# A change to a kernel

A Trainium2 kernel in raw Bass. Each change is traced through the code before it is run; then its result is given, and at the end why.

## The inputs

From the reference program:

~~~python
kernel_name = 'mk_adaln_ffn_d2_seqx_r8_230b3b'
~~~

The reference program's inputs, by name, type and shape:

~~~text
x: float32 [8, 256, 128]
itok_B_0_2: int32 [8]
itok_B_0_8: int32 [8]
L0_cond_W1: float32 [128, 32]
L0_cond_b1: float32 [32]
L0_cond_v: float32 [32]
L0_ffn_gate_weight: float32 [8, 128]
L0_ffn_w1: float32 [8, 512, 128]
L0_ffn_b1: float32 [8, 512]
L0_ffn_w2: float32 [8, 128, 512]
L0_ffn_b2: float32 [8, 128]
L1_cond_W1: float32 [10, 128, 32]
L1_cond_b1: float32 [10, 32]
L1_cond_W2: float32 [10, 32, 128]
L1_cond_b2: float32 [10, 128]
L1_cond_gamma: float32 [10, 128]
L1_cond_beta: float32 [10, 128]
L1_ffn_gate_w: float32 [128, 8]
L1_ffn_w1: float32 [8, 128, 512]
L1_ffn_b1: float32 [8, 512]
L1_ffn_w2: float32 [8, 512, 128]
L1_ffn_b2: float32 [8, 128]
L1_ffn_gamma: float32 [128]
L1_ffn_beta: float32 [128]
~~~

## The kernel

This version passes the check below. Parts that the changes do not touch are left out, as marked.

~~~python
import numpy as np
import concourse.bass as bass
from concourse import mybir
from contextlib import ExitStack
F32 = mybir.dt.float32
F32R = mybir.dt.float32r
BF16 = mybir.dt.bfloat16
F16 = mybir.dt.float16
I32 = mybir.dt.int32
U32 = mybir.dt.uint32
ACT = mybir.ActivationFunctionType
ALU = mybir.AluOpType
AX = mybir.AxisListType
B, S, D, E, H, A = 8, 256, 128, 8, 512, 32
N = B * S
NT = N // 128
# ... lines 17 to 19 left out
BIG = 1.0e30
# ... lines 21 to 32 left out
AT = {
# ... lines 34 to 66 left out
    "add": 1.5,
# ... lines 68 to 96 left out
    "rank": 17.2, "e": 16.4, "w": 20.6, "x2T": 16.9, "x2a": 17.2, "cT": 24.5, "scatter": 2.0,
}
PLACE = [LATE, MID, MID, {"s1": 5.5, "s2": 7.5, "n2a": 10.2, "lg": 17.6, "d": 17.2, "top": 17.8, "e": 19.0, "w": 21.5}]
def step_order():
    out = []
    for p in range(2):
        out += [(0, e, g, e) for g in range(GA) for e in (2 * p, 2 * p + 1)]
    out += [(0, e, g, e) for g in range(GA) for e in range(4, 8)]
    out += [(0, e, 3, e) for e in range(4, 8)]
    out += [(0, e, 3, e) for e in range(4)]
    out += [(1, e, 3, None) for e in range(E)]
    return out
KEPT = 1.8
W16 = 3.7
WARM = [52, 14, 10, 62]
SHARE, SHARE0, SHARE1 = 0.75, 1.0, 1.0
def build_adaln_ffn(nc, t, out):
    STEPS = step_order()
    NS0 = 32
    US = 4 * NS0
    UD = US + 2 * NTL
    UNITS = [("dense", s, c) for s in range(NS0) for c in range(4)]
    UNITS += [("tile", i, h) for i in range(NTL) for h in range(2)]
    UNITS += [("dense", s, c) for s in range(NS0, NS0 + E) for c in range(4)]
    SPL0 = [c for c in range(4) if c not in FULL[0]]
    NF = len(FULL[0])
    NU = len(UNITS)
    def unit0(s):
        return 4 * s if s < NS0 else UD + 4 * (s - NS0)
    RES = [("dense", s) for s in range(NS0)] + [("tile", i) for i in range(NTL)] + [("dense", s) for s in range(NS0, NS0 + E)]
    res_of = {x: q for q, x in enumerate(RES)}
    def last_unit(q):
        kind, v = RES[q]
        return unit0(v) + 3 if kind == "dense" else US + 2 * v + 1
    with ExitStack() as ctx:
        def sb(name, shape, dt=F32):
            return ctx.enter_context(nc.sbuf_tensor(name, shape, dt))
        def sem(name):
            return ctx.enter_context(nc.semaphore(name))
        scr = [nc.dram_tensor(f"gates{i}", [NT, E, 128], F32, kind="Internal").ap() for i in range(2)]
        acc = sb("acc", [128, N])
        first = sb("first", [128, E * 1024])
        w16 = first[:, :].bitcast(F16)
        ysv = first[:, 0:ND * 512].rearrange("p (s n) -> p s n", n=512)
        attn = first[:, 0:512]
        xtm = first[:, N:N + NT * (D + 1)].rearrange("p (t d) -> p t d", t=NT)
        f1 = N + NT * (D + 1)
        ETa = first[:, f1:f1 + 8 * S].rearrange("p (k s) -> p k s", k=4)
        ident = sb("ident", [128, 128])
        identb = sb("identb", [128, 128], BF16)
# ... lines 147 to 153 stand in the diff
        b1c, vc, vm = cst[:, 0:1], cst[:, 1:2], cst[:, 2:2 + 2 * B]
        vz = sb("vz", [128, 2 * B])
# ... lines 156 to 162 stand in the diff
        suf = first[0:B, f0 + 2 * S + 2:f0 + 3 * S + 4]
        cl = first[0:B, f0 + 3 * S + 4:f0 + 4 * S + 4]
        mrow = first[0:B, f0 + 4 * S + 4:f0 + 5 * S + 4]
        scol = sb("scol", [128, NT])
        rr = sb("rr", [128, 2, 2, 2])
        Gs = sb("Gs", [128, NGS, 512])
        ptm = Gs[:, 0, :].rearrange("p (k n) -> p k n", k=2)
        pT = Gs[:, 1, :].rearrange("p (k n) -> p k n", k=2)
        def ET(b):
            return ETa[:, b, :] if b < 4 else Gs[:, b - 2, :]
        gw0 = sb("gw0", [D, E])
        gw1 = sb("gw1", [D, E])
        L32 = sb("L32", [128, NT * E])
        L2 = sb("L2", [128, NT * E])
        junk = sb("junk", [128, 3, NT * E], BF16)
        G0 = sb("G0", [128, NT * E])
        cnt3 = sb("cnt3", [128, 2, 4], BF16)
        bis = sb("bis", [128, 8])
        bisj = sb("bisj", [128, 4])
        inc_i = sb("inc_i", [128, 1], I32)
        cur_i = sb("cur_i", [128, 2], I32)
        cand = sb("cand", [128, 4], I32)
        bitc = sb("bitc", [128, 16 * 3], I32)
        gT0 = sb("gT0", [128, 128])
        b1f = [sb(f"b1f{i}", [128, 4 * E]) for i in range(2)]
        b2f = sb("b2f", [E, D])
        b2T = [sb(f"b2T{i}", [D, E]) for i in range(2)]
        xh = sb("xh", [128, 2, N // 2], F16)
        xl = sb("xl", [128, 2, N // 2], F16)
        hr = sb("hr", [128, B * 128 + 2 * S], F32R)
        selr = hr[:, 0:B * 128]
        mh = hr[:, B * 128:B * 128 + S]
        ml = hr[:, B * 128 + S:B * 128 + 2 * S]
        xbh = sb("xbh", [128, 512], F16)
        xbl = sb("xbl", [128, 512], F16)
        ident16 = sb("ident16", [128, 128], F16)
        h16 = sb("h16", [128, NH, 512], F16)
        l16 = sb("l16", [128, NH, 512], F16)
        scx = nc.dram_tensor("sorted_in", [E * CAP + TS, 2 * D], F16, kind="Internal").ap()
        scy = nc.dram_tensor("sorted_out", [NTL * TS, D], F32, kind="Internal").ap()
        xs = sb("xs", [128, TA, 2 * D], F16)
        n2f = sb("n2f", [128, 4 * D])
        OH = sb("OH", [128, 2, TA, E])
        OB = sb("OB", [128, TA, E], BF16)
        wA = sb("wA", [128, TA, 2])
        triu = sb("triu", [128, 128], BF16)
        cumb = sb("cumb", [128, TA + 1, E], BF16)
        oh2 = sb("oh2", [128, 2, 4, E])
        rk4 = sb("rk4", [128, 4, E])
        region = sb("region", [128, E])
# ... lines 213 to 264 left out
        bank = [ctx.enter_context(nc.psum_tensor(f"bank{i}", [128, 512], F32)) for i in range(8)]
        ld = {}
        def load_sem(name):
            ld[name] = sem("ld_" + name)
            return ld[name]
# ... lines 270 to 272 left out
        s_hid = sem("s_hid")
        s_lo = sem("s_lo")
        s_m2 = sem("s_m2")
        s_ysv = sem("s_ysv")
        s_tmp = sem("s_tmp")
        s_tma = sem("s_tma")
        s_acc = sem("s_acc")
        s_w = sem("s_w")
        s_ws = sem("s_ws")
        s_wh = sem("s_wh")
        s_wv = sem("s_wv")
        s_w16h = sem("s_w16h")
        s_w16 = sem("s_w16")
        s_w2b = [sem(f"s_w2b{e}") for e in range(E)]
        s_w2f = sem("s_w2f")
        t_rk = sem("t_rk")
        t_ix = sem("t_ix")
        t_pl = sem("t_pl")
        t_te = sem("t_te")
        t_z = sem("t_z")
        t_zm = sem("t_zm")
        t_sc = sem("t_sc")
        t_xr = [sem(f"t_xr{i}") for i in range(NX)]
        t_tr = sem("t_tr")
        t_xl = sem("t_xl")
        t_fg = sem("t_fg")
        t_yo = sem("t_yo")
        t_ys = [sem(f"t_ys{i}") for i in range(2)]
        t_yg = [sem(f"t_yg{i}") for i in range(TA)]
        t_mo1 = sem("t_mo1")
        t_mo = sem("t_mo")
        t_moe = sem("t_moe")
        s_raw = [sem(f"s_raw{i}") for i in range(2)]
        s_G = [sem(f"s_G{i}") for i in range(NGS)]
        s_scr = sem("s_scr0")
        s_scr1 = [sem(f"s_scr1_{g}") for g in range(NG)]
        s_gtb = [sem(f"s_gtb{i}") for i in range(GA)]
        s_out = sem("s_out")
        p_at = sem("p_at")
        p_th = sem("p_th")
        p_sc = sem("p_sc")
        p_v = sem("p_v")
        p_m = sem("p_m")
        p_col = sem("p_col")
        p_pm = sem("p_pm")
        p_ex = sem("p_ex")
        p_po = sem("p_po")
        p_no = sem("p_no")
        p_tr = sem("p_tr")
        p_ev = sem("p_ev")
# ... lines 323 to 328 stand in the diff
        b_sum = sem("b_sum")
        b_upd = sem("b_upd")
        b_g = sem("b_g")
        b_gt = sem("b_gt")
        b_ev = sem("b_ev")
        m_h = sem("m_h")
        m_hs = sem("m_hs")
        m_xa = sem("m_xa")
        m_mv = sem("m_mv")
        m_rs = sem("m_rs")
        m_n1 = sem("m_n1")
        m_u = sem("m_u")
        m_xh = sem("m_xh")
        m_xs = sem("m_xs")
        m_oh = sem("m_oh")
        m_x2 = sem("m_x2")
        m_mv2 = sem("m_mv2")
        m_rs2 = sem("m_rs2")
        m_n2 = sem("m_n2")
        m_x2T = sem("m_x2T")
        m_nT = sem("m_nT")
        m_xn = sem("m_xn")
        m_sp = sem("m_sp")
        m_lg = sem("m_lg")
        m_d = sem("m_d")
        m_e = sem("m_e")
        m_dd = sem("m_dd")
        m_cw = sem("m_cw")
        m_cT = sem("m_cT")
        m_cE = sem("m_cE")
        m_one = sem("m_one")
        chain = {"dve": [sem("c_dve"), 0], "pool": [sem("c_pool"), 0], "act": [sem("c_act"), 0]}
        def link(eng, who, ins):
            c = chain[who]
            c[1] += 1
            ins.then_inc(c[0], 1)
            eng.wait_ge(c[0], c[1])
        Q = {k: [] for k in ("pe", "act", "dve", "pool", "sp")}
        def at(q, pos, fn):
            Q[q].append((pos, len(Q[q]), fn))
        def spread(q, who, pos, step, parts):
            reached = {}
            for n, part in enumerate(parts):
                def fn(eng, n=n, part=part):
                    if n:
                        eng.wait_ge(chain[who][0], reached["n"])
                    ins = part(eng)
                    if n < len(parts) - 1:
                        chain[who][1] += 1
                        reached["n"] = chain[who][1]
# ... lines 379 to 464 left out
        def misc_bank(eng, key):
# ... lines 466 to 468 left out
            return bank[i]
        regs = {}
        def tile_number(eng, name, i):
# ... lines 472 to 474 left out
            if (name, i) not in regs:
# ... lines 476 to 479 left out
                for m, r in enumerate(held):
                    regs[(name, i + m)] = eng.snap(r, donate=True, min_val=0, max_val=top)
            return regs[(name, i)]
        def expert_weights(r, off):
            return w16[:, off:off + (E - 1) * 2048 + 128][:, bass.ds(r, 128)]
        def pe_m1(u):
            kind, v, c = UNITS[u]
            o = bank[u % 4]
# ... lines 488 to 535 left out
        def pe_m2(u):
            kind, v, c = UNITS[u]
            q = res_of[(kind, v)]
            o = bank[4 + q % 2]
# ... lines 540 to 584 left out
        def act_gelu(u):
            kind, v, c = UNITS[u]
            def fn(act):
# ... lines 588 to 594 left out
                if kind == "tile":
                    for k in range(2):
                        last = act.activation(h32[:, u % NH, k * TS:k * TS + TS], bank[u % 4][:, k * TS:k * TS + TS],
                                              ACT.Gelu, bias=b1f[1][:, 2 * c + k:2 * c + k + 4 * (E - 1) + 1][:, bass.ds(r, 1)],
# ... lines 599 to 602 left out
                act.activation(h32[:, u % NH, :], bank[u % 4][:, :],
                               ACT.Gelu if layer else ACT.Gelu_apprx_tanh,
                               bias=b1f[layer][:, e * 4 + c:e * 4 + c + 1],
                               scale=1.0 / (WS * XS) if layer else 1.0 / (WS * XP)).then_inc(s_g, 1)
            return fn
        def hi_part(q, u):
            def fn(eng):
# ... lines 610 to 612 left out
                if q == "act":
                    eng.activation(dst, h32[:, u % NH, :], ACT.Copy, scale=HS).then_inc(s_hia, 1)
# ... lines 615 to 638 left out
        def keep(s):
            def fn(act):
                act.wait_ge(s_m2, 4 * s + 4)
                act.activation(ysv[:, s, :], bank[4 + s % 2][:, :], ACT.Copy).then_inc(s_ysv, 1)
# ... lines 643 to 645 left out
        def gated(i, v):
            def fn(dve):
# ... lines 648 to 655 left out
                else:
                    q = res_of[("dense", v)]
                    dve.wait_ge(s_m2, last_unit(q) + 1)
                    src = bank[4 + q % 2][:, :]
                layer, e, _, _ = STEPS[v]
                dve.scalar_tensor_tensor(o, src, b2T[layer][:, e:e + 1], Gs[:, j % NGS, :], ALU.add, ALU.mult)\
                    .then_inc(s_tmp, 1)
            return fn
        def copied(i, kind, v):
            def fn(act):
                if i >= NTMP:
                    act.wait_ge(s_acc, i - NTMP + 1)
                if kind == "moe":
                    act.wait_ge(t_moe, 4 * v + 4)
                    src = bank[mb[("moe", v)][0]]
                else:
                    act.wait_ge(m_x2T, v + 1)
                    src = bank[mb[("x2T", v)][0]]
                act.activation(tmp[:, i % NTMP, :], src[:, :], ACT.Copy).then_inc(s_tma, 1)
            return fn
        def add(i, kind, v):
            g = group_of(kind, v)
            def fn(eng):
# ... lines 679 to 684 left out
                eng.tensor_tensor(a, a, tmp[:, i % NTMP, :], ALU.add).then_inc(s_acc, 1)
            return fn
        for i, (pos, kind, v) in enumerate(terms):
# ... lines 688 to 691 left out
            if i + 1 in done0.values():
                at("dve", pos + 0.05, add(i, kind, v))
            else:
                at("pool", pos + AT["add"], add(i, kind, v))
        def load_gates(j):
# ... lines 697 to 699 left out
            def fn(sp):
# ... lines 701 to 707 left out
                sp.dma_start(Gs[:, j % NGS, :].rearrange("q (t p) -> q t p", t=4),
                             src.to_broadcast([128, 4, 128])).then_inc(s_G[j % NGS], 16)
# ... lines 710 to 741 left out
        def scale_w(k):
            def fn(eng):
                eng.wait_ge(s_raw[k % 2], loaded(k))
                raw = wraw[:, k % 2, :]
                if k == 0:
                    eng.activation(raw, raw, ACT.Copy, scale=WS).then_inc(s_ws, 1)
# ... lines 748 to 753 left out
        def high_w(k):
            raw = wraw[:, k % 2, :]
            w2r, w2h, _ = w2_parts(k)
            def by_act(act):
                act.wait_ge(s_ws, k + 1)
                act.activation(wh[:, k, :], raw[:, 0:512], ACT.Copy)
                act.activation(w2h, w2r, ACT.Copy).then_inc(s_wh, 1)
# ... lines 761 to 765 left out
        def low_w(k):
            raw = wraw[:, k % 2, :]
            w2r, w2h, w2l = w2_parts(k)
            def fn(pool):
                pool.wait_ge(s_wh, k + 1)
                pool.tensor_tensor(wl[:, k, :], raw[:, 0:512], wh[:, k, :], ALU.subtract).then_inc(s_w, 1)
                if NF:
                    pool.tensor_scalar(w2[:, k, 0:NF * 128], raw[:, 512:512 + NF * 128], HS, None, ALU.mult)
                pool.tensor_tensor(w2l, w2r, w2h, ALU.subtract).then_inc(s_wv, 1)
            return fn
        last_kept = max(where[("y", s)] for s in range(ND))
        def w16_high(k):
            e = ORDER16[k - NL]
            def fn(act):
                act.wait_ge(s_raw[k % 2], loaded(k))
                act.wait_ge(*in_tmp(last_kept))
                act.activation(w16[:, e * 2048:e * 2048 + 1024], wraw[:, k % 2, :], ACT.Copy, scale=WS).then_inc(s_w16h, 1)
            return fn
        def w16_low(k):
            e = ORDER16[k - NL]
            def fn(dve):
                dve.wait_ge(s_w16h, k - NL + 1)
                dve.scalar_tensor_tensor(w16[:, e * 2048 + 1024:e * 2048 + 2048], wraw[:, k % 2, :], WS,
                                         w16[:, e * 2048:e * 2048 + 1024], ALU.mult, ALU.subtract).then_inc(s_w16, 1)
            return fn
        for k in range(NL + E):
            if k < NL:
                at("act" if k == 0 else "pool", EX[0] - 0.5 if k == 0 else w_free(k) + 0.1, scale_w(k))
                at("act" if k == 0 else "pool", EX[0] - 0.4 if k == 0 else w_free(k) + 0.2, high_w(k))
                at("pool", w_free(k) + 0.3, low_w(k))
            else:
                at("act", w_pos(k) + AT["w16h"], w16_high(k))
                at("dve", w_pos(k) + AT["w16l"], w16_low(k))
            if k:
                at("sp", -60.0 + k if k < 2 else w_pos(k - 2) + AT["raw"], load_w(k))
        def load_w2b(e):
            def fn(sp):
                if e == 0:
                    sp.wait_ge(s_m2, US)
                raw = t["w_1"][:, e, 512:1024].rearrange("p (c n) -> p c n", c=4)[:, FULL[1][0]:4:2, :]
                sp.dma_start(w2[:, e, 0:256].rearrange("p (c n) -> p c n", c=2), raw).then_inc(s_w2b[e], 16)
            return fn
        def scale_w2b(e):
            def fn(pool):
                pool.wait_ge(s_w2b[e], 16)
                pool.tensor_scalar(w2[:, e, 0:256], w2[:, e, 0:256], WS * HS, None, ALU.mult).then_inc(s_w2f, 1)
            return fn
        for e in range(E):
            at("sp", US + 8.2 + 2.0 * e, load_w2b(e))
            at("pool", US + 14.2 + 2.0 * e, scale_w2b(e))
        for name in ("c0", "c1", "ids", "xtm", "bitc", "ident", "ty", "sel", "identb", "g0"):
# ... lines 817 to 845 stand in the diff
            act.dma_start(ids[:, :], t["ids"].rearrange("(a n) -> a n", a=1)).then_inc(ld["ids"], 16)
            act.dma_start(cst[:, :], t["cst"]).then_inc(ld["c1"], 16)
            load_x(act, 2)
            load_x(act, 3)
            act.dma_start(ty[:, :], t["ids"][0:B].rearrange("(n a) -> n a", a=1)).then_inc(ld["ty"], 16)
            act.dma_start(ident[:, :], t["ident"]).then_inc(ld["ident"], 16)
            act.dma_start(identb[:, :], t["identb"]).then_inc(ld["identb"], 16)
            act.dma_start(gw0[:, :], t["gw0"]).then_inc(ld["g0"], 16)
            act.dma_start(b1f[0][:, :], t["b1_0"]).then_inc(ld["g0"], 16)
        at("sp", -100, sp_loads)
        at("sp", -57.5, sp_loads2)
        at("act", -101, act_loads)
        for name in ("b2T0", "b2T1", "b2f1", "b1f1", "gw1", "fgr", "iota8", "sort", "lang"):
            load_sem(name)
        def sp_consts(sp):
            for i in range(2):
                sp.dma_start(b2T[i][:, :], t[f"b2T_{i}"]).then_inc(ld[f"b2T{i}"], 16)
            sp.dma_start(b2f[:, :], t["b2_1"]).then_inc(ld["b2f1"], 16)
            sp.dma_start(b1f[1][:, :], t["b1_1"]).then_inc(ld["b1f1"], 16)
            sp.dma_start(gw1[:, :], t["gw1"]).then_inc(ld["gw1"], 16)
            sp.dma_start(fgr[:, :], t["fgr"].to_broadcast([128, 2 * D])).then_inc(ld["fgr"], 16)
            sp.dma_start(iota8[:, :, :], t["iota8"]).then_inc(ld["iota8"], 16)
            sp.dma_start(triu[:, :], t["triu"]).then_inc(ld["sort"], 16)
            sp.dma_start(it256[:, :], t["it256"]).then_inc(ld["sort"], 16)
            sp.dma_start(region[:, :], t["region"]).then_inc(ld["sort"], 16)
        zr = scx.rearrange("(n p c) d -> n p (c d)", p=128, c=ZC)
        def sp_zero(i):
            def fn(sp):
                if i == 0:
                    sp.wait_ge(t_zm, 3)
                sp.dma_start(zr[i, :, :], zer[:, :].bitcast(F16)).then_inc(t_z, 16)
            return fn
        def sp_lang(b):
            def fn(sp):
                if b == 0:
                    sp.wait_ge(m_one, 3)
                r = sp.value_load(lid[0:1, b:b + 1], min_val=0, max_val=LANGS - 1)
                sp.dma_start(cw1[:, b, :], t["cw1"][bass.ds(r, 1), :, :].rearrange("a p c -> p (a c)")).then_inc(ld["lang"], 16)
                sp.dma_start(cb1[:, b:b + 1], t["cb1"][bass.ds(r, 1), :].rearrange("a p -> p a")).then_inc(ld["lang"], 16)
                sp.dma_start(cw2[0:A + 1, b, :], t["cw2"][bass.ds(r, 1), :, :].rearrange("a p c -> p (a c)"))\
                    .then_inc(ld["lang"], 16)
            return fn
        def sp_scales(sp):
            sp.wait_ge(p_no, B)
            for b in range(B):
                r = sp.value_load(lid[0:1, b:b + 1], min_val=0, max_val=LANGS - 1)
                sp.dma_start(gbc[:, b, :], t["gbc"][bass.ds(r, 1), :].to_broadcast([128, 2 * D])).then_inc(ld["lang"], 16)
        def behind(k):
            return w_pos(k - 2) + AT["raw"] + 0.1
        at("sp", behind(2), sp_consts)
        for i in range(NZ):
            at("sp", behind(3 + i // 5) + 0.1 * (i % 5), sp_zero(i))
        for b in range(B):
# ... lines 899 to 904 stand in the diff
        def pe_prologue(pe):
            pe.wait_ge(p_one, 1)
            warm(pe, WARM[0])
            pe.wait_ge(ld["c0"], 16)
            for g in range(NG):
                pe.wait_ge(ld[f"x{g}"], 16)
                last = pe.matmul(bank[0][g * A:g * A + A, :], w1c[:, :], acc[:, g * 512:g * 512 + 512], start=True, stop=True)
            last.then_inc(p_at, 1)
# ... lines 913 to 922 stand in the diff
            for l in range(2):
                last = pe.transpose(bank[5][:, l * B:l * B + B], rows[:, l * 128:l * 128 + 128], ident[0:B, 0:B])
            last.then_inc(p_sc, 1)
        def exponent(b):
            def fn(pe):
                if b == 0:
                    warm(pe, WARM[3])
# ... lines 930 to 936 stand in the diff
                    pe.wait_ge(p_ex, 2 * (b - 1))
                o = bank[EB[b]][:, :]
# ... lines 939 to 945 stand in the diff
                o = misc_bank(pe, ("po", b))
                if b == 0:
                    pe.wait_ge(ld["xtm"], 16)
                    pe.wait_ge(p_one, 2)
                pe.wait_ge(p_ex, 2 * b + 2)
                for j in range(2):
                    for l in range(2):
                        last = pe.matmul(o[:, j * 256:j * 256 + D + 1], ET(b)[:, l * S + j * 128:l * S + j * 128 + 128],
                                         xtm[:, 2 * b + l, :], start=(l == 0), stop=(l == 1))
                last.then_inc(p_po, 1)
            return fn
        def trans(b):
            def fn(pe):
                o = misc_bank(pe, ("pt", b))
                pe.wait_ge(p_no, b + 1)
                for j in range(2):
                    last = pe.transpose(o[:, j * 128:j * 128 + 128], ptm[:, b % 2, j * 128:j * 128 + 128], ident[:, :])
                last.then_inc(p_tr, 1)
            return fn
        def logit(b):
            def fn(pe):
                o = misc_bank(pe, ("pl", b))
                if b == 0:
                    pe.wait_ge(ld["g0"], 32)
                pe.wait_ge(p_ev, b + 1)
                for j in range(2):
                    last = pe.matmul(o[:, j * E:j * E + E], pT[:, b % 2, j * 128:j * 128 + 128], gw0[:, :],
                                     start=True, stop=True)
                last.then_inc(p_lg, 1)
            return fn
        def evac(b):
            def fn(act):
                act.wait_ge(p_tr, b + 1)
                if b >= 2:
                    act.wait_ge(p_lg, b - 1)
                    act.wait_ge(p_x, b - 1)
                act.activation(pT[:, b % 2, :], bank[mb[("pt", b)][0]][:, 0:256], ACT.Copy).then_inc(p_ev, 1)
            return fn
        def norm(b):
            def fn(dve):
                def ln(ins):
                    link(dve, "dve", ins)
                pb = bank[mb[("po", b)][0]]
# ... lines 989 to 995 stand in the diff
                                             rr[:, b % 2, 1, j:j + 1], None, ALU.mult)
                last.then_inc(p_no, 1)
            return fn
        def xsplit(b):
            def fn(dve):
                dve.wait_ge(p_ev, b + 1)
                o_h = xh[:, b // 4, (b % 4) * S:(b % 4) * S + S]
                o_l = xl[:, b // 4, (b % 4) * S:(b % 4) * S + S]
                link(dve, "dve", dve.tensor_scalar(o_h, pT[:, b % 2, :], XP, None, ALU.mult))
                dve.scalar_tensor_tensor(o_l, pT[:, b % 2, :], XP, o_h, ALU.mult, ALU.subtract).then_inc(p_x, 1)
            return fn
        def logcopy(b):
            def fn(dve):
                dve.wait_ge(p_lg, b + 1)
                dve.tensor_copy(L32[:, 2 * b * E:2 * b * E + 2 * E], bank[mb[("pl", b)][0]][:, 0:2 * E]).then_inc(p_lc, 1)
            return fn
        at("pe", -100, pe_prologue)
        for b in range(B):
            p = PB[b]
            at("pe", mpos[("po", b)], pooled(b))
            at("dve", p + PD[0], norm(b))
            at("pe", mpos[("pt", b)], trans(b))
            at("act", p + PD[2] if b > 1 else EX[4 + b] + 0.5, evac(b))
            at("dve", p + PD[3] if b > 1 else PT[b] + 0.1, xsplit(b))
            at("pe", mpos[("pl", b)], logit(b))
            at("dve", p + PD[5] if b > 1 else mpos[("pl", b)] + 0.1, logcopy(b))
        def act_prologue(act):
            act.wait_ge(p_one, 1)
            act.activation(junk[0:1, 0, 0:1], onesb[0:1, 0:1], ACT.Tanh)
# ... lines 1025 to 1030 stand in the diff
                act.wait_ge(p_pm, i + 1)
                for l in range(2):
                    act.activation(ET(i)[:, l * S:l * S + S], bank[EB[i]][:, l * S:l * S + S], ACT.Exp,
                                   bias=scol[:, l * B + i:l * B + i + 1], scale=-1.0).then_inc(p_ex, 1)
                if i == B - 1:
                    act.wait_ge(ld["g0"], 32)
            return fn
        for b in range(B):
            at("pe", EX[b], exponent(b))
            at("act", EX[b] + 0.45, act_exponent(b))
        at("act", -100, act_prologue)
        def dve_prologue(dve):
            def ln(ins):
                link(dve, "dve", ins)
            dve.memset(onesb[:, :], 1.0).then_inc(p_one, 1)
            dve.memset(xtm[:, :, D:D + 1], 1.0).then_inc(p_one, 1)
            dve.wait_ge(ld["c1"], 16)
            dve.tensor_scalar(vz[:, :], vm[:, :], vc[:, 0:1], None, ALU.mult).then_inc(p_v, 1)
# ... lines 1049 to 1072 stand in the diff
        def bis_count(r):
            def fn(dve):
                def ln(ins):
                    link(dve, "dve", ins)
                if r == 0:
                    dve.wait_ge(ld["bitc"], 16)
                    dve.wait_ge(p_lc, B)
                    dve.tensor_scalar(junk[:, 0, :], L32[:, :], 0.0, None, ALU.is_ge, ALU.add, accum_out=cnt3[:, 0, 0:1])\
                        .then_inc(b_cnt, 1)
                    return
                dve.wait_ge(b_upd, r)
                for i in range(3 if r > 1 else 1):
                    last = dve.tensor_scalar(junk[:, i, :], L2[:, :], cand[:, i:i + 1].bitcast(F32), None, ALU.is_ge,
                                             ALU.add, accum_out=cnt3[:, r % 2, i:i + 1])
                last.then_inc(b_cnt, 1)
            return fn
        def bis_sum(r):
            def fn(pe):
                o = misc_bank(pe, ("bis", r))
                if r == 0:
                    pe.wait_ge(p_one, 1)
                pe.wait_ge(b_cnt, r + 1)
                n = 3 if r > 1 else 1
                pe.matmul(o[:, 0:n], onesb[:, :], cnt3[:, r % 2, 0:n], start=True, stop=True).then_inc(b_sum, 1)
            return fn
        def bis_update(r):
            def fn(dve):
                def ln(ins):
                    link(dve, "dve", ins)
                o = bank[mb[("bis", r)][0]]
                dve.wait_ge(b_sum, r + 1)
                if r == 0:
                    ln(dve.tensor_scalar(bis[:, 0:1], o[:, 0:1], float(T_POS), None, ALU.is_lt))
                    ln(dve.tensor_scalar(bis[:, 1:2], bis[:, 0:1], -2.0, 1.0, ALU.mult, ALU.add))
                    ln(dve.tensor_scalar(bis[:, 2:3], bis[:, 0:1], float(KTH - T_POS), float(T_POS), ALU.mult, ALU.add))
                    ln(dve.tensor_scalar(L2[:, :], L32[:, :], bis[:, 1:2], None, ALU.mult))
                    ln(dve.memset(cur_i[:, :], 0))
                    dve.tensor_copy(cand[:, 0:3], bitc[:, 0:3]).then_inc(b_upd, 1)
                    return
                n = 3 if r > 1 else 1
                shift = 30 if r == 1 else 30 - 2 * (r - 1)
                ln(dve.tensor_scalar(bisj[:, 0:n], o[:, 0:n], bis[:, 2:3], None, ALU.is_ge, ALU.add,
                                     accum_out=bis[:, 3:4]))
                ln(dve.tensor_scalar(inc_i[:, :], bis[:, 3:4], float(2 ** shift), None, ALU.mult))
                ln(dve.tensor_tensor(cur_i[:, r % 2:r % 2 + 1], cur_i[:, (r + 1) % 2:(r + 1) % 2 + 1], inc_i[:, :],
                                     ALU.bitwise_or))
                if r < 16:
                    dve.tensor_tensor(cand[:, 0:3], bitc[:, 3 * r:3 * r + 3],
                                      cur_i[:, r % 2:r % 2 + 1].to_broadcast([128, 3]), ALU.bitwise_or)\
                        .then_inc(b_upd, 1)
                else:
                    ln(dve.tensor_scalar(bis[:, 4:5], cur_i[:, 0:1].bitcast(F32), bis[:, 1:2], None, ALU.mult))
# ... lines 1125 to 1135 left out
        def gates0_ev(act):
            act.wait_ge(b_gt, 1)
            act.activation(gT0[:, :], bank[mb[("gT0", 0)][0]][:, 0:128], ACT.Copy,
# ... lines 1139 to 1145 left out
        def mid(g):
            m = M0[g]
            def pe_h(pe):
# ... lines 1149 to 1152 left out
                for i in range(2):
                    b = 2 * g + i
                    last = pe.matmul(o[0:A, i * S:i * S + S], cw1[:, b, :], acc[:, b * S:b * S + S], start=True, stop=True)
                last.then_inc(m_h, 1)
            def act_h(act):
                o = bank[mb[("h", g)][0]]
# ... lines 1159 to 1164 left out
                for i in range(2):
                    b = 2 * g + i
                    act.activation(hTs[0:A, i * S:i * S + S], o[0:A, i * S:i * S + S], ACT.Relu,
                                   bias=cb1[:, b:b + 1]).then_inc(m_hs, 1)
# ... lines 1169 to 1194 left out
            def rstd(k, ready, done):
                def fn(pool):
                    pool.wait_ge(ready, g + 1)
                    link(pool, "pool", pool.tensor_scalar(rs[:, k, :], mv[:, k, :, 1], EPS, None, ALU.add))
                    pool.tensor_tensor(rs[:, k, :], rs[:, k, :], mhalf[:, :], ALU.pow).then_inc(done, 1)
                return fn
            def dve_s1(dve):
                o = bank[mb[("xa", g)][0]]
# ... lines 1203 to 1211 left out
            def dve_s2(dve):
# ... lines 1213 to 1217 left out
                for i in range(4):
                    last = dve.scalar_tensor_tensor(x2[:, i * 128:i * 128 + 128], n1[:, i * 128:i * 128 + 128], rs[:, 0, i:i + 1],
                                                    gbc[:, 2 * g + i // 2, D:2 * D], ALU.mult, ALU.add)
# ... lines 1221 to 1234 left out
            def dve_n2(dve):
# ... lines 1236 to 1240 left out
                for i in range(4):
                    last = dve.scalar_tensor_tensor(n2f[:, i * 128:i * 128 + 128], n1[:, i * 128:i * 128 + 128], rs[:, 1, i:i + 1],
                                                    fgr[:, D:2 * D], ALU.mult, ALU.add)
# ... lines 1244 to 1246 left out
            def act_rows(act):
                act.wait_ge(m_n2, g + 1)
                act.activation(rows_of(0), n2f[:, :].rearrange("p (t d) -> p t d", t=4), ACT.Copy).then_inc(m_xh, 1)
# ... lines 1250 to 1265 left out
            def act_xn(act):
                o = bank[mb[("nT", g)][0]]
# ... lines 1268 to 1270 left out
                act.activation(xn32[:, :], o[:, :], ACT.Copy, scale=1.0 / XS).then_inc(m_xn, 1)
# ... lines 1272 to 1283 left out
            def dve_lg(dve):
                o = bank[mb[("lg", g)][0]][:, 0:32].rearrange("p (t e) -> p t e", t=4)
# ... lines 1286 to 1293 left out
            def choice():
# ... lines 1295 to 1317 left out
                def _(dve):
                    for k in range(2):
                        last = dve.tensor_tensor(oh[:, k, :, :], iota8[:, :, :], ixf[:, :, k:k + 1].to_broadcast([128, 4, E]),
                                                 ALU.is_equal)
# ... lines 1322 to 1324 left out
                if g < GA:
                    @part
                    def _(dve):
# ... lines 1328 to 1331 left out
                        return dve.tensor_tensor(OB[:, sl, :], oh[:, 0, :, :], oh[:, 1, :, :], ALU.add)
                    for i in range(4 * g, 4 * g + 4):
                        @part
                        def _(dve, i=i):
                            ins = dve.tensor_tensor(cumb[:, i + 1, :], cumb[:, i, :], OB[:, i, :], ALU.add)
# ... lines 1337 to 1340 left out
            def weights():
# ... lines 1342 to 1345 left out
                def _(dve):
                    dve.wait_ge(m_oh, g + 1)
                    dve.wait_ge(m_e, g + 1)
                    return dve.tensor_scalar(c4[:, :, 0], ee[:, :], 1.0, None, ALU.add)
# ... lines 1350 to 1356 left out
                def _(dve):
# ... lines 1358 to 1361 left out
                    for k in range(2):
                        last = dve.tensor_tensor(oh[:, k, :, :], oh[:, k, :, :], wk[:, :, k:k + 1].to_broadcast([128, 4, E]),
# ... lines 1364 to 1366 left out
                def _(dve):
                    dve.tensor_tensor(cw[:, :, :], oh[:, 0, :, :], oh[:, 1, :, :], ALU.add).then_inc(m_cw, 1)
# ... lines 1369 to 1373 left out
            def act_cE(act):
# ... lines 1375 to 1377 left out
                act.activation(cwT[:, :], bank[mb[("cT", g)][0]][0:32, 0:128], ACT.Copy,
# ... lines 1379 to 1389 left out
            spread("dve", "dve", m + after("stats", g), 0.15, stats(bank[mb[("xa", g)][0]], 0, m_mv, ready1))
# ... lines 1391 to 1430 left out
        def rank(g):
            sl = slice(4 * g, 4 * g + 4)
            def add_region(dve):
# ... lines 1434 to 1436 left out
                o = bank[mb[("rk", g)][0]]
                return dve.tensor_tensor(rk4[:, :, :], o[:, 0:4 * E].rearrange("p (t e) -> p t e", e=E),
                                         region[:, :].unsqueeze(1).to_broadcast([128, 4, E]), ALU.add)
# ... lines 1440 to 1443 left out
            def total(dve):
                return dve.tensor_reduce(pk[:, :, sl], oh2[:, :, :, :], AX.X, ALU.add)
# ... lines 1446 to 1452 left out
        def _(dve):
            dve.wait_ge(t_zm, 3)
            dve.wait_ge(t_rk, GA)
            return dve.tensor_scalar(ci[:, :], bank[mb[("rk", GA - 1)][0]][:, 4 * E:5 * E], float(TS - 1), None, ALU.add)
# ... lines 1457 to 1463 left out
        def _(dve):
            dve.tensor_scalar(e8[:, 2, :], e8[:, 0, :], -1.0, float(CAP), ALU.mult, ALU.add)
            return dve.tensor_tensor_scan(e8[:, 1, :], e8[:, 0, :], zer[:, 0:E], 0.0, ALU.add, ALU.add)
        @tiles
        def _(dve):
            return dve.tensor_tensor(cmp_[:, :, :], e8[:, 1:2, :].to_broadcast([128, NTL, E]),
                                     it256[:, :].unsqueeze(2).to_broadcast([128, NTL, E]), ALU.is_le)
        @tiles
        def _(dve):
            dve.tensor_reduce(tef[:, 0, :], cmp_[:, :, :], AX.X, ALU.add)
            return dve.tensor_tensor(cmp2[:, :, :], cmp_[:, :, :], e8[:, 2:3, :].to_broadcast([128, NTL, E]), ALU.mult)
        @tiles
        def _(dve):
            return dve.tensor_reduce(tef[:, 1, :], cmp2[:, :, :], AX.X, ALU.add)
        @tiles
        def _(dve):
            dve.tensor_scalar(tei[:, 0, :], tef[:, 0, :], float(E - 1), 2048.0, ALU.min, ALU.mult)
            dve.tensor_scalar(tei[:, 1, :], tef[:, 0, :], float(E - 1), 4.0, ALU.min, ALU.mult)
            return dve.tensor_tensor(tef[:, 1, :], tef[:, 1, :], it256[:, :], ALU.add)
        @tiles
        def _(dve):
            dve.tensor_scalar(tei[:, 2, :], tef[:, 1, :], float(E * CAP), None, ALU.min).then_inc(t_te, 1)
# ... lines 1486 to 1496 left out
        def _(dve):
            for k in range(2):
                last = dve.tensor_tensor(OH[:, k, :, :], OH[:, k, :, :], e8[:, 3:4, :].to_broadcast([128, TA, E]), ALU.mult)
            return last
        @places
        def _(dve):
            return dve.tensor_reduce(pk2[:, :, :], OH[:, :, :, :], AX.X, ALU.add)
        @places
        def _(dve):
            return dve.tensor_tensor(pk2[:, :, :], pk2[:, :, :], pk[:, :, :], ALU.add)
# ... lines 1507 to 1509 left out
        def scatter(g, i, k):
            def fn(pool):
# ... lines 1512 to 1516 left out
                pool.indirect_dma_start(scx, bass.IndirectOffsetOnAxis(idx[:, k, i:i + 1], 0), xs[:, i, :], None)\
# ... lines 1518 to 1536 left out
        def tile(i):
            p = tpos(i)
            def sp_in(sp):
# ... lines 1540 to 1545 left out
                r = tile_number(sp, "sp", i)
                sp.dma_start(xr[:, i % NX, :, :], scx[bass.ds(r, TS), :].rearrange("(z p) d -> p z d", p=128))\
# ... lines 1548 to 1558 left out
            def evac_x(eng):
# ... lines 1560 to 1562 left out
                o = bank[mb[("t", i)][0]][:, :].bitcast(F16)
                eng.tensor_copy(xt[:, i % NX, :], o[:, 0:2 * TS]).then_inc(t_xl, 1)
            def dve_y(dve):
# ... lines 1566 to 1568 left out
                dve.tensor_scalar(yo[:, i % 2, :], bank[4 + res_of[("tile", i)] % 2][:, 0:2 * D], 1.0 / (WS * HS), None,
# ... lines 1570 to 1581 left out
        def gather(i, k):
            n = 2 * i + k
            def fn(pool):
# ... lines 1585 to 1589 left out
                pool.indirect_dma_start(yg[:, n, :], None, scy, bass.IndirectOffsetOnAxis(idx2[:, k, i:i + 1], 0))\
                    .then_inc(t_yg[i], 16)
            return fn
        def weigh(i):
            def fn(dve):
# ... lines 1595 to 1601 left out
                dve.scalar_tensor_tensor(mo[:, i % 2, :], yg[:, n, :], wA[:, i, 1:2], mo1[:, i % 2, :],
                                         ALU.mult, ALU.add).then_inc(t_mo, 1)
            return fn
        def moe(i):
            g = i // 4
            def fn(pe):
# ... lines 1608 to 1611 left out
                else:
                    o = bank[mb[("moe", g)][0]]
# ... lines 1614 to 1625 left out
        def pool_consts(pool):
            pool.memset(selr[:, :].bitcast(F32), 0.0).then_inc(t_zm, 1)
            pool.memset(hr[:, B * 128:B * 128 + 2 * S].bitcast(F32), 0.0).then_inc(t_zm, 1)
# ... lines 1629 to 1635 left out
            pool.memset(base[:, :], float(np.float32(np.e)))
# ... lines 1637 to 1677 left out
def constants():
    def bf(v):
        return (np.ascontiguousarray(v, np.float32).view(np.uint32) >> 16).astype(np.uint16)
    l = np.arange(S)[:, None]
    j = np.arange(S)[None, :]
    allowed = np.stack([l <= j, l >= j, l != j])
    mask = np.where(allowed, 0.0, BIG).astype(np.float32)
    cnt = allowed.sum(axis=1).astype(np.float32)
    maskt = np.zeros((3, 128, 514), np.float32)
    for c in range(2):
        maskt[:, :, c * S:c * S + S] = mask[:, c * 128:c * 128 + 128, :]
        maskt[:, :, 2 * S + c] = cnt[:, c * 128:c * 128 + 128]
# ... lines 1690 to 1700 left out
    return {
        "maskt": bf(maskt),
# ... lines 1703 to 1705 left out
        "identb": bf(np.eye(128)),
# ... lines 1707 to 1712 left out
def kernel(**inputs):
# ... lines 1714 to 1719 left out
    a = {
        "xT": c(x.T),
        "xtm": c(x.reshape(NT, 128, D).transpose(1, 0, 2)),
        "ids": c(np.concatenate([i["itok_B_0_2"], i["itok_B_0_8"]])),
# ... lines 1724 to 1753 left out
    for name in ("maskt", "identb", "triu"):
# ... lines 1755 to 1758 left out
    return c(np.asarray(r.results[0]["out_T"]).T).reshape(B, S, D)
~~~

## The check

Each version is built for the chip and then run in the instruction-level simulator with its race detector on. The run must end, and the outputs must be finite and agree with the reference within bounds. A version can fail by a data race, a semaphore race, a deadlock, NaN or inf, wrong values, a read of memory that it has not written, or a refusal by the build. The simulator fills memory that was never written with NaN and refuses most reads of bytes that still belong to an earlier tile.

## Change 1, to the kernel above

~~~diff
--- before.py
+++ after.py
@@ -147,7 +147,7 @@
         gTb = sb("gTb", [E, N])
         onesb = sb("onesb", [128, 128], BF16)
         mg = sb("mg", [128, B * 257])
-        maskt = mg[:, :].bitcast(BF16).rearrange("p (b n) -> p b n", b=B)
+        maskt = mg[:, 0:3 * 257].bitcast(BF16).rearrange("p (k n) -> p k n", k=3)
         gbc = mg[:, 0:B * 2 * D].rearrange("p (b n) -> p b n", b=B)
         w1c = sb("w1c", [D, A])
         cst = sb("cst", [128, 2 + 2 * B])
@@ -156,7 +156,7 @@
         ty = sb("ty", [B, 1], I32)
         ids = sb("ids", [1, 2 * B], I32)
         tyr, lid = ids[:, 0:B], ids[:, B:2 * B]
-        is_t = sb("is_t", [B, 4])
+        off_t = sb("off_t", [B, 4])
         f0 = N + NT * (D + 1) + 8 * S
         rows = first[0:B, f0:f0 + S]
         pre = first[0:B, f0 + S:f0 + 2 * S + 2]
@@ -323,6 +323,7 @@
         p_lg = sem("p_lg")
         p_x = sem("p_x")
         p_row = sem("p_row")
+        p_off = sem("p_off")
         p_lc = sem("p_lc")
         p_one = sem("p_one")
         b_cnt = sem("b_cnt")
@@ -817,29 +818,19 @@
             load_sem(name)
         for g in range(NG):
             load_sem(f"x{g}")
-        for b in range(B):
-            load_sem(f"mask{b}")
+        load_sem("mask")
         def load_x(eng, g):
             eng.dma_start(acc[:, g * 512:g * 512 + 512], t["xT"][:, g * 512:g * 512 + 512]).then_inc(ld[f"x{g}"], 16)
-        def load_mask(eng, b):
-            r = eng.value_load(tyr[0:1, b:b + 1], min_val=0, max_val=2)
-            eng.dma_start(maskt[:, b, :], t["maskt"][bass.ds(r, 1), :, :].rearrange("a p c -> p (a c)"))\
-                .then_inc(ld[f"mask{b}"], 16)
         def sp_loads(sp):
             sp.dma_start(w1c[:, :], t["w1c"]).then_inc(ld["c0"], 16)
             load_x(sp, 0)
             load_x(sp, 1)
-            sp.wait_ge(ld["ids"], 16)
-            for b in range(0, B, 2):
-                load_mask(sp, b)
+            sp.dma_start(maskt[:, :, :], t["maskt"].rearrange("k p c -> p k c")).then_inc(ld["mask"], 16)
             load_w(0)(sp)
             sp.dma_start(xtm[:, :, 0:D], t["xtm"]).then_inc(ld["xtm"], 16)
         def pool_loads(pool):
             pool.wait_ge(t_zm, 1)
             pool.dma_start(selr[0:B, :], t["sel"]).then_inc(ld["sel"], 16)
-            pool.wait_ge(ld["ids"], 16)
-            for b in range(1, B, 2):
-                load_mask(pool, b)
         def sp_loads2(sp):
             sp.dma_start(bitc[:, :], t["bitc"]).then_inc(ld["bitc"], 16)
         def act_loads(act):
@@ -899,6 +890,12 @@
             at("sp", behind(6 + b // 4) + 0.1 * (b % 4), sp_lang(b))
         at("sp", 14, sp_scales)
         EB = [0, 1, 2, 3, 4, 5, 4, 5]
+        kinds = {}
+        def mask_kind(eng, name, b):
+            if name not in kinds:
+                eng.wait_ge(ld["ids"], 16)
+                kinds[name] = [eng.value_load(tyr[0:1, i:i + 1], min_val=0, max_val=2) for i in range(B)]
+            return bass.ds(kinds[name][b], 1)
         def warm(pe, n):
             for _ in range(n):
                 pe.matmul(bank[7][:, 0:128], onesb[:, :], onesb[:, :], start=True, stop=True)
@@ -913,10 +910,11 @@
             warm(pe, WARM[1])
             pe.wait_ge(p_v, 1)
             pe.wait_ge(p_th, 1)
-            for p in range(2):
-                last = pe.matmul(bank[4][0:B, 0:S], vz[:, p * B:p * B + B], attn[:, p * S:p * S + S],
-                                 start=(p == 0), stop=(p == 1))
-            last.then_inc(p_sc, 1)
+            for o in (bank[4], bank[6]):
+                for p in range(2):
+                    last = pe.matmul(o[0:B, 0:S], vz[:, p * B:p * B + B], attn[:, p * S:p * S + S],
+                                     start=(p == 0), stop=(p == 1))
+                last.then_inc(p_sc, 1)
             warm(pe, WARM[2])
             pe.wait_ge(ld["ident"], 16)
             pe.wait_ge(p_row, 1)
@@ -930,7 +928,7 @@
                     pe.wait_ge(p_m, 1)
                     pe.wait_ge(ld["sel"], 16)
                     pe.wait_ge(ld["identb"], 16)
-                pe.wait_ge(ld[f"mask{b}"], 16)
+                    pe.wait_ge(ld["mask"], 16)
                 if b == 5:
                     pe.wait_ge(p_col, 1)
                 if b >= 6:
@@ -939,7 +937,8 @@
                 sl = selr[:, b * 128:b * 128 + 128]
                 pe.matmul(o, sl, mh.unsqueeze(1).to_broadcast([128, 2, S]), start=True, stop=False)
                 pe.matmul(o, sl, ml.unsqueeze(1).to_broadcast([128, 2, S]), start=False, stop=False)
-                pe.matmul(o, identb[:, :], maskt[:, b, 0:512], start=False, stop=True).then_inc(p_pm, 1)
+                pe.matmul(o, identb[:, :], maskt[:, mask_kind(pe, "pe", b), 0:512].rearrange("p a n -> p (a n)"),
+                          start=False, stop=True).then_inc(p_pm, 1)
             return fn
         def pooled(b):
             def fn(pe):
@@ -989,7 +988,8 @@
                 dve.wait_ge(p_po, b + 1)
                 if b >= 2:
                     dve.wait_ge(p_tr, b - 1)
-                ln(dve.tensor_tensor(rr[:, b % 2, 0, :], pb[:, D:512:256], maskt[:, b, 512:514], ALU.mult))
+                ln(dve.tensor_tensor(rr[:, b % 2, 0, :], pb[:, D:512:256],
+                                     maskt[:, mask_kind(dve, "dve", b), 512:514].rearrange("p a n -> p (a n)"), ALU.mult))
                 ln(dve.reciprocal(rr[:, b % 2, 1, :], rr[:, b % 2, 0, :]))
                 for j in range(2):
                     last = dve.tensor_scalar(ptm[:, b % 2, j * 128:j * 128 + 128], pb[:, j * 256:j * 256 + D],
@@ -1025,6 +1025,10 @@
             act.wait_ge(ld["c1"], 16)
             act.wait_ge(p_at, 1)
             act.activation(attn, bank[0][:, :], ACT.Tanh, bias=b1c[:, :]).then_inc(p_th, 1)
+            act.wait_ge(p_off, 1)
+            act.wait_ge(p_sc, 2)
+            act.activation(rows, bank[6][0:B, 0:S], ACT.Copy).then_inc(p_row, 1)
+            act.activation(cl[:, :], bank[6][0:B, 0:S], ACT.Identity, bias=off_t[:, 2:3]).then_inc(p_row, 1)
             act.wait_ge(p_col, 1)
         def act_exponent(i):
             def fn(act):
@@ -1049,24 +1053,22 @@
             dve.memset(pre[:, 0:1], -BIG)
             dve.memset(suf[:, S + 1:S + 2], -BIG)
             dve.wait_ge(ld["ty"], 16)
-            dve.tensor_scalar(is_t[:, 0:1], ty[:, :], 0.0, None, ALU.is_equal)
-            ln(dve.tensor_scalar(is_t[:, 1:2], ty[:, :], 1.0, None, ALU.is_equal))
-            ln(dve.tensor_tensor(is_t[:, 3:4], is_t[:, 0:1], is_t[:, 1:2], ALU.add))
-            ln(dve.tensor_scalar(is_t[:, 2:3], is_t[:, 3:4], -1.0, 1.0, ALU.mult, ALU.add))
+            for k in range(3):
+                last = dve.tensor_scalar(off_t[:, k:k + 1], ty[:, :], float(k), -BIG, ALU.is_equal, ALU.mult)
+            last.then_inc(p_off, 1)
+            dve.wait_ge(p_off, 1)
             dve.wait_ge(t_zm, 2)
             dve.wait_ge(p_sc, 1)
-            dve.tensor_copy(rows, bank[4][0:B, 0:S]).then_inc(p_row, 1)
-            dve.wait_ge(p_row, 1)
-            ln(dve.tensor_tensor_scan(pre[:, 1:S + 1], rows[:, :], rows[:, :], -BIG, ALU.max, ALU.max))
-            ln(dve.tensor_tensor_scan(suf[:, S:0:-1], rows[:, ::-1], rows[:, ::-1], -BIG, ALU.max, ALU.max))
-            dve.wait_ge(p_sc, 2)
-            dve.tensor_copy(scol[:, :], bank[5][:, 0:NT]).then_inc(p_col, 1)
-            ln(dve.tensor_tensor(cl[:, :], pre[:, 0:S], suf[:, 2:S + 2], ALU.max))
-            ln(dve.tensor_scalar(cl[:, :], cl[:, :], is_t[:, 2:3], None, ALU.mult))
-            ln(dve.scalar_tensor_tensor(cl[:, :], pre[:, 1:S + 1], is_t[:, 0:1], cl[:, :], ALU.mult, ALU.add))
-            ln(dve.scalar_tensor_tensor(mrow, suf[:, 1:S + 1], is_t[:, 1:2], cl[:, :], ALU.mult, ALU.add))
+            sc, low = bank[4][0:B, 0:S], pre[:, 0:1].to_broadcast([B, S])
+            ln(dve.tensor_tensor_scan(pre[:, 1:S + 1], sc, low, -BIG, ALU.max, ALU.max))
+            ln(dve.tensor_tensor_scan(suf[:, S:0:-1], sc[:, ::-1], low, -BIG, ALU.max, ALU.max))
+            dve.wait_ge(p_row, 2)
+            ln(dve.scalar_tensor_tensor(cl[:, :], pre[:, 0:S], off_t[:, 1:2], cl[:, :], ALU.add, ALU.max))
+            ln(dve.scalar_tensor_tensor(mrow, suf[:, 2:S + 2], off_t[:, 0:1], cl[:, :], ALU.add, ALU.max))
             ln(dve.tensor_copy(mh[0:B, :], mrow))
             dve.tensor_tensor(ml[0:B, :], mrow, mh[0:B, :].bitcast(F32), ALU.subtract).then_inc(p_m, 1)
+            dve.wait_ge(p_sc, 3)
+            dve.tensor_copy(scol[:, :], bank[5][:, 0:NT]).then_inc(p_col, 1)
         at("dve", -100, dve_prologue)
         NALL = N * E
         T_POS = NALL - KTH + 1
~~~

### Trace

1. The hunks in order:
 - `maskt` becomes a 3-kind view of `mg[:, 0:771]`.
 - `is_t` becomes `off_t` [8, 4]. `p_off` is new.
 - Eight mask semaphores become `ld["mask"]`, with one DMA on SP. The ids waits on SP and Pool go.
 - `mask_kind` caches eight register values per engine.
 - The score matmuls write banks 4 and 6, so `p_sc` reaches 1, 2, then 3 for the transposes.
 - Exponent waits for the mask once and picks a kind by register. `norm` picks its kind by register too, on VectorE.
 - ScalarE writes `rows` and `cl` from bank 6, taking `p_row` to 1 and 2.
 - VectorE scans bank 4 directly, combines by offsets, and moves `scol` after `p_m`.

2. Mask shape. 3*257 = 771 fp32 words hold 1542 bf16, which is 3*514. The source is (3, 128, 514), viewed as p k c, so the DMA shapes agree. Kind 2 starts at element 1028 and ends at 1542, inside the view. The bounds `max_val=2` and size 1 keep every dynamic access inside. The operand `maskt[:, ds, 0:512]` flattens [128, 1, 512] to [128, 512], which matches the 2 x 256 output columns. Columns 512:514 hold the counts, as `constants()` fills them.

3. Who orders the mask read? PE waits `ld["mask"]` at 16 with one DMA on that semaphore, at b = 0. VectorE has no such wait, but `norm(b)` waits `p_po` at b + 1, and `pooled(b)` follows exponent(0) through `p_ex`, so the landing is ordered. The overwrite by `gbc`, which shares `mg`, waits `p_no` at 8. That follows all eight norms, and through `p_po` all eight mask matmuls. Both directions hold.

4. Register loads. On each engine the first `mask_kind` emits `wait_ge(ld["ids"], 16)`, then eight `value_load`s from `tyr`. On PE this falls between the `ml` matmul and the mask matmul of b = 0. Nothing else writes bank 0 meanwhile, and the flags are unchanged. On VectorE it falls in `norm(0)`. Later b reuse the cached value. Eight more held registers per engine is modest. `tile_number` holds registers in the same style, though its full text is left out; the Trainium skill does not give the register count.

5. Score matmuls. For bank 4, p = 0 starts and p = 1 stops, then `p_sc` = 1. Bank 6 repeats this, then `p_sc` = 2. Transposes to bank 5 give 3. All three come from PE in program order, and the Trainium skill's page on TensorE says MATMULs complete in that order. The waits at 1 (VectorE), 2 (ScalarE) and 3 (VectorE) therefore each have one meaning.

6. PSUM conflicts. VectorE scans bank 4 while PE goes on to 6, 7 and 5, and ScalarE reads 6. These are different banks. Who writes bank 4 next? It is exponent(4), after `p_m` = 1, which follows both scans. Bank 6 can next be written only by a misc user. PE stops at `p_m` in exponent(0); `p_m` follows `p_row` >= 2, so both ScalarE reads have finished. Bank 5 is next written by exponent(5), guarded by `p_col`. Bank 0 was read by Tanh, and `p_th` was waited for. No pair overlaps.

7. `off_t`. Three tensor_scalars write columns 0 to 2 as (ty == k) * -1e30, and the last gives `p_off` = 1. VectorE is a strict FIFO, and both VectorE and ScalarE wait for `p_off`. The memsets of `pre[:, 0:1]` and `suf[:, S+1]` precede that instruction. The DRAIN alone would not make them visible, but here the wait on the later increment stands between them and the scans. So `low` = -1e30 is written before it is read.

8. Scan legality. in0 is PSUM fp32 and in1 is an SBUF step-0 view of one column, so only one tensor input comes from PSUM. The output `pre[:, 1:S+1]` does not overlap `pre[:, 0:1]`. The second scan reads bank 4 with step -1, element aligned. Both operators are max, so the -1e30 operand changes nothing. The values equal the old running maxima.

9. Values by kind, with cl0 = rows + off2. cl = max(pre[j] + off1, cl0), where `pre[:, 0:S]` is the exclusive prefix. mrow = max(suf[j+2] + off0, cl), with an exclusive suffix.
 - Kind 0 drops the suffix and keeps self and prefix (l <= j).
 - Kind 1 drops the prefix and keeps l >= j.
 - Kind 2 drops self and keeps l != j.
At j = 0 of kind 0, pre = -1e30 and self wins. At j = 0 of kind 1 the prefix is -2e30, finite in fp32. At j = 255 of kind 2, suf = -1e30 and the prefix wins. When off is zero, adding it is exact. Every mrow is a real score, so `mh` and `ml` stay finite.

10. ScalarE block. `rows` (Copy) gives `p_row` 1 and `cl` (Identity, bias `off_t[:, 2:3]`) gives 2. PE waits 1 and needs only `rows`; VectorE waits 2 and needs `cl`. One FIFO engine makes both increments. The bias covers 8 partitions from 0, as do input and output. `cl` occupies 6160 + 772 to 7188 of `first` (8192 words), clear of `rows` at 6160 to 6416.

11. Deadlock check. ScalarE waits `p_off` (VectorE, needing only loads) and `p_sc` 2 (PE, needing `p_v` and Tanh). VectorE waits `p_row` 2, gives `p_m`, then waits `p_sc` 3, which PE reaches from `p_row` 1 and `ident`. ScalarE then waits `p_col`. No cycle exists. Exps read `scol` after `p_col`.

12. Removed waits. Pool has no printed reader of `ids` left. SP has two: `sp_scales` waits `p_no` at 8, which follows VectorE's ids wait. `sp_lang(0)` waits only `m_one` at 3 before `value_load(lid...)`. Is the ids landing still ordered for it? The act queue's issue order alone does not show completion. `sp_lang` sits at `behind(6)`, after `load_w(6)`, whose raw slot must be released by expert 4's preparation. STEPS uses expert 4 first at step 12, unit 48. If `w_pos(4)` lies near there, SP has already passed `sp_scales` at 14, with `p_no` = 8, and hence the ids wait. `w_pos`, `load_w` and the m_one increments are left out, so this rests on placement and is the weakest point.

13. The printed lines order every new access. Values, banks and counts agree with the old meaning. The riskiest access is SP's `lid` read, closed by `sp.wait_ge(p_no, B)` if `behind(6)` exceeds 14. The next riskiest is the VectorE mask read, closed by `dve.wait_ge(p_po, b + 1)`. The forecast is a pass, with a race on `ids` as the remaining risk.

Verdict before the run: it passes the check (chance of passing: 81 in 100).

### Result

The version passed the check. It also gave the right result on a Trainium2 chip.

## Why change 1 passed

A near version failed with a data race:

~~~text
RaceCondition: Single-core race (core 0)
READ(first) without proper synchronization with prior op WRITE(first) which is DVE instruction #4, but this READ is only synchronized with DVE instructions through #3.
Prior Instruction I-6974 : DVE Memset out=[dt.float32@first_set+6416:[[8192, 8], [1, 1]]] mode=Const constant=4048155338 
[cut]
~~~

From that version to this one:

~~~diff
--- before.py
+++ after.py
@@ -1057,4 +1057,5 @@
                 last = dve.tensor_scalar(off_t[:, k:k + 1], ty[:, :], float(k), -BIG, ALU.is_equal, ALU.mult)
             last.then_inc(p_off, 1)
+            dve.wait_ge(p_off, 1)
             dve.wait_ge(t_zm, 2)
             dve.wait_ge(p_sc, 1)
~~~

The easiest place to break is the first scan on VectorE. Its second input is `low`, a broadcast of `pre[:, 0:1]`, which `dve.memset(pre[:, 0:1], -BIG)` wrote earlier on the same engine. That memset has no increment of its own. `dve.wait_ge(p_off, 1)` closes the gap: the increment sits on the last `off_t` operation, issued after both memsets on a strict FIFO engine.

The near version lacks only that wait. `pre` starts at f0 + S = 6160 + 256 = 6416, the offset in the message, and the constant is -1e30 in fp32. Counting VectorE operations gives memset `onesb` 1, memset `xtm` 2, `vz` 3, memset `pre` 4. `p_sc` follows `p_v`, so it orders only the first three, exactly "only synchronized with DVE instructions through #3". The reader is cut from the message and is likely the first scan.

Before the change, the `ln(...)` waits on the `is_t` operations stood between the memset and the scans. The rule comes from the message, and the Trainium skill's page on VectorE agrees: the DRAIN does not make a same-engine read after write safe. Whether the near version gives wrong values on a chip is not run.

The trace in hindsight. The forecast was right. Step 7 decided it: it names the memset, the scan that reads `low` and the later increment that orders them, and it rejects the DRAIN as protection. Step 13 ranks the `lid` read and the mask read as riskiest and leaves out `low`, the access that the near run shows failing. Step 12 rests on left-out lines (`w_pos`, `load_w`, `GA`), and step 6 on the left-out `misc_bank` for later users of bank 6. Step 4 leaves the register count open; the build accepted it. The clean race check settles the doubt on `ids` for this version in the simulator, and the chip run shows a right result without proving that order.

To carry over. When a rewrite removes chained waits on one engine and makes an earlier memset an operand of a later operation there, find the increment, on the memset or a later compute instruction of that engine, that the reader still waits for, or an explicit drain between them; a wait tied to an older instruction does not cover it.
